# A change to a kernel

A Trainium2 kernel in raw Bass. Each change is traced through the code before it is run; then its result is given, and at the end why.

## The inputs

From the reference program:

~~~python
kernel_name = 'mk_cond_seq_d1_seqx_r2_8215a7'
~~~

The reference program's inputs, by name, type and shape:

~~~text
x: float32 [4, 1024, 512]
cond_1024: float32 [4, 512]
L0_cond_g1: float32 [1]
L0_cond_g2: float32 [1]
L0_cond_gq: float32 [1]
L0_cond_gk: float32 [1]
L0_cond_Wqkv: float32 [1536, 512]
L0_cond_bqkv: float32 [1536]
L0_cond_Wproj: float32 [512, 512]
L0_cond_bproj: float32 [512]
L0_cond_Wfc1: float32 [2048, 512]
L0_cond_bfc1: float32 [2048]
L0_cond_Wfc2: float32 [512, 2048]
L0_cond_bfc2: float32 [512]
L0_cond_Wada: float32 [3072, 512]
L0_cond_bada: float32 [3072]
~~~

## The kernel

This version passes the check below. Parts that the changes do not touch are left out, as marked.

~~~python
from contextlib import ExitStack
import concourse.bass as bass
from concourse import mybir
F32 = mybir.dt.float32
F32R = mybir.dt.float32r
ALU = mybir.AluOpType
ACT = mybir.ActivationFunctionType
P = 128
B, T, D = 4, 1024, 512
H, DH = 16, 32
FF = 4 * D
KT = D // P
HG = P // DH
NG = H // HG
CH = 512
NH = T // CH
NT = T // P
CT = CH // P
NC = B * NH
STEPS = NH * NT
BSTEPS = NG * STEPS
ADDS = NT - 1
NM = FF // P
RING = 3
EPS2 = 1e-24
LN_SCALE = 2.0 ** 16
LN_BIAS = 8 * 0.6931471805599453
NA_NOW = 2 * D // CH
NA_LATER = 6 * D // CH - NA_NOW
SAFE = 64.0
UNITS = (("k", 0), ("q", 0), ("k", 1), ("q", 1))
NU = len(UNITS)
BUNITS = NG * NU
def products(steps):
    return {steps * u + i: (u, i, steps) for u in range(NU) for i in range(steps)}
SLOW = [products(4)] * (NG - 2) + [products(3)]
SLOW_END = [{st: u for st, (u, i, steps) in t.items() if i == steps - 1} for t in SLOW]
FAST = {3: ("v", 0), 4: ("v", 1), 5: ("v", 2), 6: ("u", 0), 7: ("u", 1), 8: ("v", 3), 9: ("v", 4),
        10: ("u", 2), 11: ("u", 3), 12: ("v", 5), 13: ("v", 6), 14: ("v", 7)}
FAST_END = {s: x[1] for s, x in FAST.items() if x[0] == "u"}
FAST_V = {s: x[1] for s, x in FAST.items() if x[0] == "v"}
def later(table, steps):
    return {s + steps: x for s, x in table.items()}
def of_batch(slow, tight, fast):
    table = {}
    for g in range(NG):
        after = (slow, tight, fast)[max(0, g - NG + 3)]
        for st, u in later(SLOW_END[g] if g < NG - 1 else FAST_END, after).items():
            table[g * STEPS + st] = (0, g + 1, u) if g < NG - 1 else (1, 0, u)
    return {l % BSTEPS: (ahead - l // BSTEPS, g, u) for l, (ahead, g, u) in table.items()}
RAW, SUM, INV, FIN = of_batch(1, 1, 1), of_batch(3, 2, 2), of_batch(4, 3, 3), of_batch(5, 4, 4)
FAST_VOUT = later(FAST_V, 1)
FAST_STAT = {t - 1: t for t in range(NT)}
FAST_TURN = later(FAST_STAT, 1)
FAST_HOUT = later(FAST_STAT, 2)
FAST_SPLIT = later(FAST_STAT, 3)
AHEAD = 3
XS = 3
ROWS, COMPACT, INVERT, INVERTED, SPREAD, OUT = 1, 2, 4, 4, 5, 7
SEEN = HG * CH // P
def full(ap):
    return ap.bitcast(F32)
def build_setup(nc, small, dram, wq_hi, wq_lo):
    with ExitStack() as ctx:
        def sb(name, shape, dt=F32):
            return ctx.enter_context(nc.sbuf_tensor(name, shape, dt))
        def sem(name):
            return ctx.enter_context(nc.semaphore(name))
        NA = NA_NOW
# ... lines 70 to 79 left out
        pa = [ctx.enter_context(nc.psum_tensor(f"pa{n}", [P, CH], F32)) for n in range(NA)]
        c_in, bias_in, gain_in = sem("c_in"), sem("bias_in"), sem("gain_in")
        wada_in = [sem(f"wada_in{n}") for n in range(NA)]
# ... lines 83 to 88 left out
        def _(sp):
            sp.dma_start(cT[:], dram["cT"].rearrange("(k p) b -> p k b", p=P)).then_inc(c_in, 16)
            for n, g in enumerate(("g1", "g2", "gq", "gk")):
                sp.dma_start(gains[:, n:n + 1], dram[g].rearrange("(a n) -> a n", a=1).broadcast_to([P, 1])).then_inc(gain_in, 16)
            sp.dma_start(bada[:], dram["bada"][0:NA * CH].rearrange("(a n) -> a n", a=1).broadcast_to([B, NA * CH])).then_inc(bias_in, 16)
            for n in range(NA):
                sp.dma_start(wada[:, :, n * CH:(n + 1) * CH],
                             dram["wadaT"][:, n * CH:(n + 1) * CH].rearrange("(k p) n -> p k n", p=P)).then_inc(wada_in[n], 16)
            sp.wait_ge(ada_out, NA)
            sp.dma_start(dram["ada_b"], ada[:]).then_inc(ada_stored, 16)
            sp.wait_ge(ada_stored, 16)
        @block.gpsimd
        def _(pool):
            ident, bones = small["ident"], small["head_ones"]
            pool.memset(ident[:], 0.0).then_inc(zeroed, 1)
            pool.memset(bones[:], 0.0).then_inc(zeroed, 1)
            pool.memset(small["ones"][:], 1.0).then_inc(masks, 1)
            pool.memset(small["minus_half"][:], -0.5).then_inc(masks, 1)
            pool.memset(small["ln_bias"][:], LN_BIAS).then_inc(masks, 1)
            pool.wait_ge(zeroed, 2)
            pool.affine_select(out=ident[:], in_=ident[:], compare_op=ALU.not_equal, fill=1.0, base=0,
                               pattern=[[-1, P]], channel_multiplier=1).then_inc(masks, 1)
            for h in range(HG):
                r = slice(h * DH, (h + 1) * DH)
                pool.wait_ge(masks, 4 + h)
                pool.memset(bones[r, r], 1.0).then_inc(masks, 1)
        @block.scalar
        def _(act):
            for n in range(3):
                act.dma_start(wstage[:, :, n * D:(n + 1) * D],
                              dram["wqkvT"][:, n * D:(n + 1) * D].rearrange("(k p) n -> p k n", p=P)).then_inc(wqkv_in[n], 16)
            act.preload_act_table_set("natural_log_exp_and_others")
            act.wait_ge(c_in, 16)
            nc.scalar.activation(ce[:], cT[:], ACT.Exp, scale=-1.0).then_inc(exp_c, 1)
            for n in range(3):
                s = slice(n * D, (n + 1) * D)
                act.wait_ge(wqkv_in[n], 16)
                nc.scalar.activation(wq_hi[:, :, s], wstage[:, :, s], ACT.Copy).then_inc(high, 1)
        @block.tensor
        def _(pe):
            pe.wait_ge(silu_c, 1)
            for n in range(NA):
                pe.wait_ge(wada_in[n], 16)
                for k in range(KT):
                    mm = nc.tensor.matmul(pa[n][0:B, :], silu[:, k, :], wada[:, k, n * CH:(n + 1) * CH],
                                          start=(k == 0), stop=(k == KT - 1))
                mm.then_inc(ada_mm, 1)
        @block.vector
        def _(dve):
            dve.wait_ge(exp_c, 1)
            nc.vector.tensor_scalar(ce[:], ce[:], 1.0, None, ALU.add).then_inc(sig_c, 1)
            dve.wait_ge(sig_c, 1)
            nc.vector.reciprocal(cs[:], ce[:]).then_inc(sig_c, 1)
            dve.wait_ge(sig_c, 2)
            nc.vector.tensor_tensor(silu, cT[:], cs[:], ALU.mult).then_inc(silu_c, 1)
            dve.wait_ge(gain_in, 64)
            nc.vector.tensor_scalar(small["x_gain"][:], gains[:, 0:1], float(D) ** 0.5, None, ALU.mult).then_inc(gain_chain, 1)
            nc.vector.tensor_scalar(small["y_gain"][:], gains[:, 1:2], float(D) ** 0.5, None, ALU.mult).then_inc(gain_chain, 1)
            nc.vector.tensor_scalar(small["s_gain"][:], gains[:, 2:3], gains[:, 3:4], float(DH) ** 0.5,
                                    ALU.mult, ALU.mult).then_inc(gain_chain, 1)
            dve.wait_ge(gain_chain, 3)
            nc.vector.tensor_scalar(tmp[:, 0:1], small["s_gain"][:], -1.0, None, ALU.mult).then_inc(gain_chain, 1)
            dve.wait_ge(gain_chain, 4)
            nc.vector.tensor_tensor(tmp[:, 1:2], tmp[:, 0:1], small["s_gain"][:], ALU.max).then_inc(gain_chain, 1)
            dve.wait_ge(gain_chain, 5)
            nc.vector.tensor_scalar(tmp[:, 2:3], tmp[:, 1:2], -1.0, SAFE, ALU.mult, ALU.add).then_inc(gain_chain, 1)
            dve.wait_ge(gain_chain, 6)
            nc.vector.tensor_scalar(small["shift"][:], tmp[:, 2:3], 0.0, None, ALU.min).then_inc(gain_chain, 1)
            for n in range(3):
                s = slice(n * D, (n + 1) * D)
                dve.wait_ge(high, n + 1)
                nc.vector.tensor_tensor(wq_lo[:, :, s], wstage[:, :, s], full(wq_hi[:, :, s]), ALU.subtract).then_inc(low, 1)
            dve.wait_ge(bias_in, 16)
            for n in range(NA):
                dve.wait_ge(ada_mm, n + 1)
                s = slice(n * CH, (n + 1) * CH)
                nc.vector.tensor_tensor(ada[:, s], pa[n][0:B, :], bada[:, s], ALU.add).then_inc(ada_out, 1)
def build_attention(nc, small, dram, wq_hi, wq_lo):
    with ExitStack() as ctx:
        def sb(name, shape, dt=F32):
            return ctx.enter_context(nc.sbuf_tensor(name, shape, dt))
        def sem(name):
            return ctx.enter_context(nc.semaphore(name))
# ... lines 172 to 177 left out
        probs = [sb(f"probs{s}", [P, HG, CH]) for s in range(RING)]
        sums = sb("sums", [P, HG, CH])
# ... lines 180 to 196 left out
        scores = [ctx.enter_context(nc.psum_tensor(f"scores{p}", [P, 2, CH], F32)) for p in range(2)]
        pv = [ctx.enter_context(nc.psum_tensor(f"pv{h}", [P, CH], F32)) for h in range(NH)]
        gemm = ctx.enter_context(nc.psum_tensor("gemm", [P, CH], F32))
        aux = ctx.enter_context(nc.psum_tensor("aux", [P, CH], F32))
# ... lines 201 to 205 left out
        ADA_LOAD = {3 + 2 * i: i for i in range(NA_LATER)}
        ADA_MM, ADA_MADE, ADA_STORED = 12, 13, 14
# ... lines 208 to 218 left out
        qk_mm, exp_done, pv_mm = sem("qk_mm"), sem("exp_done"), sem("pv_mm")
        add_v, add_p = sem("add_v"), sem("add_p")
# ... lines 221 to 223 left out
        block = ctx.enter_context(nc.Block())
        def unit_no(b, g, u):
            return b * BUNITS + g * NU + u
        def half_no(b, g, h):
            return b * (NG * NH) + g * NH + h
        def step_no(b, g, st):
            return b * BSTEPS + g * STEPS + st
        def spread_no(b, hh):
            return b * (NG * NH - 1) + hh
        def ended_at(g, st, steps):
            l = g * STEPS + st - steps
            return l // NT - 1 if l >= NT and l % NT == 0 and (st < STEPS or steps >= NT) else None
        def adds_before(l):
            return ADDS * (l // NT) + max(1, l % NT)
        def unit_at(stage, b, g, st, more, alone):
            ahead, group, u = stage.get(g * STEPS + st, (None, None, None)) if st < STEPS else (None, None, None)
            if ahead is None or (ahead == 1 and not more) or (ahead == 0 and alone):
                return None
            return b + ahead, group, u
        def tile_at(table_fast, b, g, st, more):
            at = st - (NG - 1 - g) * STEPS
            return (b + 1, table_fast[at]) if more and at in table_fast else None
        def stages(attend, b_of_loop):
            for st in range(min(FAST_STAT), STEPS + 1):
                attend(-1, NG - 1, st, True, alone=True)
            with b_of_loop(0, B - 1) as b:
                for g in range(NG):
                    for st in range(STEPS):
                        attend(b, g, st, True)
                attend(b, NG - 1, STEPS, True)
            for g in range(NG):
                for st in range(STEPS):
                    attend(B - 1, g, st, False)
            attend(B - 1, NG - 1, STEPS, False)
        @block.sync
        def _(sp):
            def load_x(b, t):
                sp.wait_ge(turned, b * NT + max(0, t - XS + 1))
                sp.dma_start(xt[t % XS][:], dram["x"][b, t * P:(t + 1) * P, :]).then_inc(x_in[t % XS], 16)
            def step(b, g, st, more, alone=False):
                fin = unit_at(FIN, b, g, st, more, alone)
                t = tile_at(FAST_STAT, b, g, st, more)
                if (alone and st == min(FAST_STAT)) or (more and g == NG - 2 and st == STEPS - NT):
                    load_x(b + 1, 0)
                    sp.wait_ge(h_moved, (b + 1) * NT)
                    sp.dma_start(mod[:], dram["ada_b"][b + 1, 0:2 * D].rearrange("(j p) -> p j", p=P),
                                 allow_slow_non_contiguous=True).then_inc(mod_in, 16)
                    for k in range(1, XS - 1):
                        load_x(b + 1, k)
                if alone and st == min(FAST_STAT):
                    sp.dma_start(v_bias[:], dram["bqkv"][2 * D:3 * D].rearrange("(a n) -> a n", a=1).broadcast_to([P, D])).then_inc(const_in, 16)
                    sp.dma_start(qk_bias[:], dram["bqkT"]).then_inc(const_in, 16)
                if t and t[1] + XS - 1 < NT:
                    load_x(t[0], t[1] + XS - 1)
                hh = None if alone else ended_at(g, st, OUT)
                if hh is not None:
                    store_o(b, hh)
                if fin:
                    fb, fg, u = fin
                    which, half = UNITS[u]
                    n = unit_no(fb, fg, u)
                    scratch = dram["parts"][u]
                    sp.wait_ge(part_lo, n + 1)
                    sp.dma_start(scratch.rearrange("c p n -> p c n"), full(parts[:])).then_inc(parts_stored, 16)
                    sp.wait_ge(parts_stored, 16 * (n + 1))
                    src = scratch.rearrange("c (h d) n -> c d h n", h=HG)
                    if which == "k":
                        dst, got = k_stack[fg % 2][:, :, half * CH:(half + 1) * CH], k_in[fg % 2][half]
                        first_step = (fb * NG + fg - 1) * STEPS
                        if alone:
                            first_step = 0
                    else:
                        dst, got = q_stack[half], q_in[half]
                        if not alone:
                            sp.wait_ge(qk_mm, 2 * ((fb * NG + fg - 1) * STEPS + (half + 1) * NT))
                    if which == "k" and not alone:
                        sp.wait_ge(qk_mm, 2 * first_step)
                    for a in range(2):
                        for c in range(2):
                            r = slice((2 * a + c) * DH, (2 * a + c + 1) * DH)
                            part = a if which == "k" else c
                            sp.dma_start(full(dst[r]), src[part]).then_inc(got, 16)
                if not alone and st == STEPS:
                    store_o(b, NG * NH - 1)
                if alone and st == ADA_STORED:
                    sp.wait_ge(ada_made, NA_LATER)
                    for i, r in enumerate(ada_rows):
                        for h in range(NH):
                            sp.dma_start(dram["ada_c"].rearrange("(b h) n -> b h n", h=NH)[:, h, i * CH:(i + 1) * CH], o_out[r, :]).then_inc(ada_stored, 16)
            def store_o(b, hh):
                sp.wait_ge(o_done, b * NG * NH + hh + 1)
                sp.dma_start(dram["heads_out"][b * NH + hh % NH, (hh // NH) * P:(hh // NH + 1) * P, :], o_out[:]).then_inc(o_stored, 16)
            stages(step, sp.Fori)
            sp.wait_ge(o_stored, 16 * B * NG * NH)
            sp.wait_ge(ada_stored, 16 * NA_LATER * NH)
        @block.tensor
        def _(pe):
            def qk(b, g, st, p):
                half, j = st // NT, st % NT
                s = g % 2
                if p == 0:
                    if st == 0 or st == NT // 2:
                        pe.wait_ge(k_in[s][st // (NT // 2)], 64 * (2 * b + g // 2 + 1))
                    if st % NT == 0:
                        pe.wait_ge(q_in[half], 64 * (NG * b + g + 1))
                n = step_no(b, g, st)
                if st > 0 or g > 0:
                    pe.wait_ge(exp_done, 2 * (n - 1) + p + 1)
                else:
                    pe.wait_ge(exp_done, 2 * BSTEPS * b)
                for i in range(2):
                    h = 2 * p + i
                    mm = nc.tensor.matmul(scores[p][:, i, :], k_stack[s][:, h, j * P:(j + 1) * P], q_stack[half][:, h, :],
                                          start=True, stop=True)
                mm.then_inc(qk_mm, 1)
            def weigh(b, l):
                g, st = l // STEPS, l % STEPS
                half, j = st // NT, st % NT
                n = b * BSTEPS + l
                pe.wait_ge(exp_done, 2 * n + 2)
                if g == 0 and half == 0:
                    pe.wait_ge(v_copied, b * NT + j + 1)
                if j == 0:
                    pe.wait_ge(o_done, b * NG * NH + max(0, g * NH + half - NH + 1))
                for h in range(HG):
                    mm = nc.tensor.matmul(pv[half][h * DH:(h + 1) * DH, :], v_now[:, j, (g * HG + h) * DH:(g * HG + h + 1) * DH],
                                          probs[l % RING][:, h, :], start=(j == 0), stop=(j == NT - 1))
                mm.then_inc(pv_mm, 1)
            def row_sums(b, hh, waits):
                pe.wait_ge(add_v, (b * NG * NH + hh + 1) * ADDS)
                pe.wait_ge(add_p, (b * NG * NH + hh + 1) * ADDS)
                aux_wait(waits)
                for h in range(HG):
                    mm = nc.tensor.matmul(aux[h * DH:(h + 1) * DH, :], small["ones"][:], sums[:, h, :], start=True, stop=True)
                mm.then_inc(rs_mm, 1)
            def aux_wait(waits):
                for s, v in waits:
                    pe.wait_ge(s, v)
            def aux_before(b, g, st, more, alone, kind):
                first = g * STEPS + st + (kind == "turn")
                coming = [(l // BSTEPS + SUM[l % BSTEPS][0], *SUM[l % BSTEPS][1:]) for l in range(first, first + BSTEPS)
                          if l % BSTEPS in SUM]
                ahead, group, u = [x for x in coming if not (alone and x[0] == 0)][0]
                if not more and ahead > 0:
                    group, u = 0, 0
                done = [(ss_moved, unit_no(b + ahead, group, u))]
                done.append((h_moved, (b + 1) * NT + (sum(1 for s in FAST_TURN if s < st) if more and g == NG - 1 else 0)))
                if not alone:
                    l = g * STEPS + st
                    ended = sum(1 for m in range(NT + ROWS, l + 1, NT) if m < l or kind != "rows")
                    done.append((rows_moved, b * NG * NH + ended))
                return done
            def gemm_free(b, g, st):
                fast = g == NG - 1
                if fast:
                    pe.wait_ge(v_moved, (b + 1) * NT + sum(1 for s in FAST_V if s < st))
                    pe.wait_ge(raw_done, unit_no(b + 1, 0, 0) + sum(1 for s in FAST_END if s < st))
                else:
                    pe.wait_ge(v_moved, (b + 1) * NT)
                    pe.wait_ge(raw_done, unit_no(b, g + 1, SLOW[g][st][0]))
            def unit_products(b, g, u, lo, hi):
                which, half = UNITS[u]
# ... lines 386 to 393 left out
            def v_products(t, lo, hi):
                c = slice(t * P, (t + 1) * P)
                terms = [(h, w, k) for k in range(KT) for h, w in ((h_hi, wq_hi), (h_hi, wq_lo), (h_lo, wq_hi))]
                for n in range(lo, hi):
                    h, w, k = terms[n]
                    mm = nc.tensor.matmul(gemm[:], h[:, k, c], w[:, k, 2 * D:3 * D], start=(n == 0), stop=(n == len(terms) - 1))
                if hi == len(terms):
                    mm.then_inc(v_mm, 1)
            def fill(b, g, st, more, part, alone):
                N = 3 * KT
                if g < NG - 1 and st in SLOW[g]:
                    u, i, steps = SLOW[g][st]
                    if part == 0 and i == 0:
                        gemm_free(b, g, st)
                    lo, mid, hi = i * N // steps, i * N // steps + N // steps // 2, (i + 1) * N // steps
                    unit_products(b, g + 1, u, *((lo, mid) if part == 0 else (mid, hi)))
                if g == NG - 1 and more and st in FAST:
                    kind, x = FAST[st]
                    if part == 0:
                        gemm_free(b, g, st)
                        if kind == "v":
                            pe.wait_ge(lo_done, (b + 1) * NT + x + 1)
                        else:
                            pe.wait_ge(lo_done, (b + 1) * NT + (UNITS[x][1] + 1) * CT)
                    lo = part * N // 2
                    if kind == "v":
                        v_products(x, lo, lo + N // 2)
                    else:
                        unit_products(b + 1, 0, x, lo, lo + N // 2)
                if part == 1:
                    un = unit_at(SUM, b, g, st, more, alone)
                    if un:
                        pe.wait_ge(sq_done, unit_no(*un) + 1)
                        aux_wait(aux_before(b, g, st, more, alone, "squares"))
                        nc.tensor.matmul(aux[:], small["head_ones"][:], squares[:], start=True, stop=True).then_inc(ss_mm, 1)
                    t = tile_at(FAST_TURN, b, g, st, more)
                    if t:
                        pe.wait_ge(x_normed, t[0] * NT + t[1] + 1)
                        aux_wait(aux_before(b, g, st, more, alone, "turn"))
                        for k in range(KT):
                            mm = nc.tensor.transpose(aux[:, k * P:(k + 1) * P], xt[t[1] % XS][:, k * P:(k + 1) * P], small["ident"][:])
                        mm.then_inc(turned, 1)
            def step(b, g, st, more, alone=False):
                l = g * STEPS + st
                if alone:
                    fill(b, g, st, more, 0, True)
                    fill(b, g, st, more, 1, True)
                    if st == ADA_MM:
                        for k in range(KT):
                            for i, r in enumerate(ada_rows):
                                if k == 0:
                                    pe.wait_ge(ada_w_in[i], 16)
                                mm = nc.tensor.matmul(scores[0][r, 0, :], silu[:, k, :], ada_w[i][:, k, :], start=(k == 0), stop=(k == KT - 1))
                        mm.then_inc(ada_mm, 1)
                    if st == STEPS:
                        pe.wait_ge(ada_made, NA_LATER)
                    return
                if st == STEPS:
                    weigh(b, l - 1)
                    row_sums(b, NG * NH - 1, aux_before(b, g, st, more, False, "rows"))
                    return
                qk(b, g, st, 0)
                if l > NT and l % NT == ROWS:
                    row_sums(b, l // NT - 1, aux_before(b, g, st, more, False, "rows"))
                fill(b, g, st, more, 0, False)
                qk(b, g, st, 1)
                fill(b, g, st, more, 1, False)
                if l > 0:
                    weigh(b, l - 1)
            stages(step, pe.Fori)
        @block.scalar
        def _(act):
            act.preload_act_table_set("natural_log_exp_and_others")
            def step(b, g, st, more, alone=False):
                l = g * STEPS + st
                if alone and st in ADA_LOAD:
                    i = ADA_LOAD[st]
                    cols = slice((NA_NOW + i) * CH, (NA_NOW + i + 1) * CH)
                    act.dma_start(ada_w[i], dram["wadaT"][:, cols].rearrange("(k p) n -> p k n", p=P)).then_inc(ada_w_in[i], 16)
                    act.dma_start(inverse[ada_rows[i], :], dram["bada"][cols].rearrange("(a n) -> a n", a=1).broadcast_to([B, CH])).then_inc(ada_bias_in, 16)
                if alone and st == STEPS:
                    act.wait_ge(ada_made, NA_LATER)
                t = tile_at(FAST_SPLIT, b, g, st, more)
                if t:
                    act.wait_ge(h_moved, t[0] * NT + t[1] + 1)
                    nc.scalar.activation(h_hi[:, :, t[1] * P:(t[1] + 1) * P], h_full[:], ACT.Copy).then_inc(hi_done, 1)
                for p in range(2):
                    if not alone and st < STEPS:
                        if l >= RING:
                            if p == 0:
                                act.wait_ge(pv_mm, b * BSTEPS + l - RING + 1)
                                act.wait_ge(add_v, b * NG * NH * ADDS + adds_before(l - RING))
                            else:
                                act.wait_ge(add_p, b * NG * NH * ADDS + adds_before(l - RING))
                        elif l == 0:
                            act.wait_ge(pv_mm, b * BSTEPS)
                            act.wait_ge(add_v, b * NG * NH * ADDS)
                            act.wait_ge(add_p, b * NG * NH * ADDS)
                        act.wait_ge(qk_mm, 2 * step_no(b, g, st) + p + 1)
                        nc.scalar.activation(probs[l % RING][:, 2 * p:2 * p + 2, :], scores[p][:], ACT.Exp,
                                             bias=small["shift"][:]).then_inc(exp_done, 1)
                hh = None if alone else ended_at(g, st, ROWS)
                if hh is not None:
                    n = b * NG * NH + hh
                    act.wait_ge(rs_mm, n + 1)
                    act.wait_ge(o_done, n)
                    nc.scalar.activation(inverse[:], aux[:], ACT.Copy).then_inc(rows_moved, 1)
                    act.wait_ge(rows_moved, n + 1)
                    act.dma_start(dram["rows"], inverse[0:P:DH, :]).then_inc(rows_stored, 16)
                hh = None if alone else ended_at(g, st, COMPACT)
                if hh is not None:
                    act.wait_ge(rows_stored, 16 * (spread_no(b, hh) + 1))
                    act.dma_start(compact[:], dram["rows"].rearrange("h (r n) -> (h r) n", n=SEEN)).then_inc(compact_in, 16)
                hh = None if alone else ended_at(g, st, INVERTED)
                if hh is not None:
                    act.wait_ge(inverted, spread_no(b, hh) + 1)
                    act.dma_start(dram["inverse"].rearrange("h (r n) -> (h r) n", n=SEEN), compact[:]).then_inc(inverse_stored, 16)
                hh = None if alone else ended_at(g, st, SPREAD)
                if hh is not None:
                    act.wait_ge(inverse_stored, 16 * (spread_no(b, hh) + 1))
                    for h in range(HG):
                        act.dma_start(inverse[h * DH:(h + 1) * DH, :], dram["inverse"][h:h + 1, :].broadcast_to([DH, CH])).then_inc(inverse_in, 16)
                un = unit_at(INV, b, g, st, more, alone)
                if un:
                    n = unit_no(*un)
                    act.wait_ge(ss_moved, n + 1)
                    nc.scalar.activation(norms[:], norms[:], ACT.Ln, scale=LN_SCALE).then_inc(ln_done, 1)
                    act.wait_ge(ln_done, n + 1)
                    nc.scalar.activation(norms[:], norms[:], ACT.Exp, scale=-0.5, bias=small["ln_bias"][:]).then_inc(norm_done, 1)
            stages(step, act.Fori)
        @block.gpsimd
        def _(pool):
            def add(b, l):
                j = l % NT
                hh = b * NG * NH + l // NT
                if j == 0:
                    return
                pool.wait_ge(exp_done, 2 * (b * BSTEPS + l) + 2)
                if j == 1:
                    pool.wait_ge(rs_mm, hh)
                    a = probs[(l - 1) % RING][:, 2:4, :]
                else:
                    pool.wait_ge(add_p, hh * ADDS + j - 1)
                    a = sums[:, 2:4, :]
                nc.gpsimd.tensor_tensor(sums[:, 2:4, :], a, probs[l % RING][:, 2:4, :], ALU.add).then_inc(add_p, 1)
            def step(b, g, st, more, alone=False):
                l = g * STEPS + st
                t = tile_at(FAST_SPLIT, b, g, st, more)
                if t:
                    c = slice(t[1] * P, (t[1] + 1) * P)
                    pool.wait_ge(hi_done, t[0] * NT + t[1] + 1)
                    nc.gpsimd.tensor_tensor(h_lo[:, :, c], h_full[:], full(h_hi[:, :, c]), ALU.subtract).then_inc(lo_done, 1)
                if not alone and l > 0:
                    add(b, l - 1)
                t = tile_at(FAST_STAT, b, g, st, more)
                if t:
                    n, k = t[0] * NT + t[1], t[1]
                    pool.wait_ge(stat_clamped, n + 1)
                    nc.gpsimd.tensor_tensor(x_inv[:, k:k + 1], x_sqc[:, k:k + 1], small["minus_half"][:, 0:1], ALU.pow).then_inc(inv_done, 1)
                un = unit_at(RAW, b, g, st, more, alone)
                if un:
                    n, r = unit_no(*un), raw[un[2] % 2]
                    pool.wait_ge(raw_done, n + 1)
                    pool.wait_ge(ss_mm, n)
                    nc.gpsimd.tensor_tensor(squares[:], r[:], r[:], ALU.mult).then_inc(sq_done, 1)
            stages(step, pool.Fori)
        @block.vector
        def _(dve):
            def add(b, l):
                j = l % NT
                hh = b * NG * NH + l // NT
                if j == 0:
                    return
                dve.wait_ge(exp_done, 2 * (b * BSTEPS + l) + 1)
                if j == 1:
                    dve.wait_ge(rs_mm, hh)
                    a = probs[(l - 1) % RING][:, 0:2, :]
                else:
                    dve.wait_ge(add_v, hh * ADDS + j - 1)
                    a = sums[:, 0:2, :]
                nc.vector.tensor_tensor(sums[:, 0:2, :], a, probs[l % RING][:, 0:2, :], ALU.add).then_inc(add_v, 1)
            def output(b, hh):
                n = b * NG * NH + hh
                if hh == 0:
                    dve.wait_ge(ada_stored, 16 * NA_LATER * NH)
                if hh < NG * NH - 1:
                    dve.wait_ge(inverse_in, 16 * HG * (spread_no(b, hh) + 1))
                else:
                    dve.wait_ge(rs_mm, n + 1)
                    dve.wait_ge(o_done, n)
                    nc.vector.reciprocal(inverse[:], aux[:]).then_inc(rows_moved, 1)
                    dve.wait_ge(rows_moved, n + 1)
                dve.wait_ge(pv_mm, b * BSTEPS + (hh + 1) * NT)
                dve.wait_ge(o_stored, 16 * n)
                nc.vector.tensor_tensor(o_out[:], pv[hh % NH][:], inverse[:], ALU.mult).then_inc(o_done, 1)
            def invert(b, hh):
                dve.wait_ge(compact_in, 16 * (spread_no(b, hh) + 1))
                nc.vector.reciprocal(compact[:], compact[:]).then_inc(inverted, 1)
            def raw_out(un, alone):
                n = unit_no(*un)
                which, _ = UNITS[un[2]]
                col = (0 if which == "q" else NG) + un[1]
                dve.wait_ge(unit_mm, n + 1)
                if not alone or un[2] >= 2:
                    dve.wait_ge(part_lo, n - 1)
                nc.vector.tensor_scalar(raw[un[2] % 2][:], gemm[:], qk_bias[:, col:col + 1], None, ALU.add).then_inc(raw_done, 1)
            def v_out(b, t):
                dve.wait_ge(v_mm, b * NT + t + 1)
                if t == 0:
                    dve.wait_ge(const_in, 32)
                dve.wait_ge(v_copied, b * NT)
                nc.vector.tensor_tensor(v_next[:, t, :], gemm[:], v_bias[:], ALU.add).then_inc(v_moved, 1)
            def statistics(b, t):
                n = b * NT + t
                dve.wait_ge(x_in[t % XS], 16 * (b * len(range(t % XS, NT, XS)) + t // XS + 1))
                dve.wait_ge(stat_clamped, n)
                nc.vector.tensor_tensor_reduce(unused[:], xt[t % XS][:], xt[t % XS][:], 1.0, 0.0, ALU.mult, ALU.add,
                                               x_sq[:, t:t + 1]).then_inc(stat, 1)
                dve.wait_ge(stat, n + 1)
                nc.vector.tensor_scalar(x_sqc[:, t:t + 1], x_sq[:, t:t + 1], EPS2, None, ALU.max).then_inc(stat_clamped, 1)
            def normalise(b, t):
                dve.wait_ge(inv_done, b * NT + t + 1)
                nc.vector.tensor_scalar(xt[t % XS][:], xt[t % XS][:], x_inv[:, t:t + 1], small["x_gain"][:],
                                        ALU.mult, ALU.mult).then_inc(x_normed, 1)
            def h_out(b, t):
                n = b * NT + t
                if t == 0:
                    dve.wait_ge(mod_in, 16 * (b + 1))
                    dve.wait_ge(h_moved, n)
                    nc.vector.tensor_scalar(scale1[:], mod[:, KT:2 * KT], 1.0, None, ALU.add).then_inc(mod_ready, 1)
                dve.wait_ge(turned, n + 1)
                dve.wait_ge(mod_ready, b + 1)
                dve.wait_ge(lo_done, n)
                for k in range(KT):
                    mv = nc.vector.tensor_scalar(h_full[:, k, :], aux[:, k * P:(k + 1) * P], scale1[:, k:k + 1],
                                                 mod[:, k:k + 1], ALU.mult, ALU.add)
                mv.then_inc(h_moved, 1)
            def sums_out(un):
                dve.wait_ge(ss_mm, unit_no(*un) + 1)
                dve.wait_ge(normed, unit_no(*un))
                nc.vector.tensor_scalar(norms[:], aux[:], EPS2, None, ALU.max).then_inc(ss_moved, 1)
# ... lines 635 to 644 left out
            def step(b, g, st, more, alone=False):
                l = g * STEPS + st
                if not alone and l < NT - AHEAD:
                    take_v(b, l + AHEAD)
                raw_u = unit_at(RAW, b, g, st, more, alone)
                sum_u = unit_at(INV, b, g, st, more, alone)
                fin_u = unit_at(FIN, b, g, st, more, alone)
                fin_first = fin_u and raw_u and (raw_u[2] - fin_u[2]) % 2 == 0
                fin_second = fin_u and sum_u and not fin_first
                if fin_first:
                    make_parts(fin_u)
                if raw_u:
                    raw_out(raw_u, alone)
                t = tile_at(FAST_VOUT, b, g, st, more)
                if t:
                    v_out(*t)
                t = tile_at(FAST_TURN, b, g, st, more)
                if t:
                    normalise(*t)
                if fin_second:
                    make_parts(fin_u)
                if not alone and ended_at(g, st, OUT) is not None:
                    output(b, ended_at(g, st, OUT))
                if not alone and ended_at(g, st, INVERT) is not None:
                    invert(b, ended_at(g, st, INVERT))
                if sum_u:
                    sums_out(sum_u)
                t = tile_at(FAST_HOUT, b, g, st, more)
                if t:
                    h_out(*t)
                if not alone and l > 0:
                    add(b, l - 1)
                t = tile_at(FAST_STAT, b, g, st, more)
                if t:
                    statistics(*t)
                if fin_u and not fin_first and not fin_second:
                    make_parts(fin_u)
                if alone and st == ADA_MADE:
                    dve.wait_ge(ada_mm, 1)
                    dve.wait_ge(ada_bias_in, 16 * NA_LATER)
                    for r in ada_rows:
                        nc.vector.tensor_tensor(o_out[r, :], scores[0][r, 0, :], inverse[r, :], ALU.add).then_inc(ada_made, 1)
                if st == STEPS and more:
                    dve.wait_ge(pv_mm, (b + 1) * BSTEPS)
                    for j in range(AHEAD):
                        take_v(b + 1, j)
                if not alone and st == STEPS:
                    output(b, NG * NH - 1)
            def take_v(b, j):
                dve.wait_ge(v_moved, b * NT + j + 1)
                nc.vector.tensor_copy(v_now[:, j, :], v_next[:, j, :]).then_inc(v_copied, 1)
            stages(step, dve.Fori)
def build_mlp(nc, small, dram):
    with ExitStack() as ctx:
        def sb(name, shape, dt=F32):
            return ctx.enter_context(nc.sbuf_tensor(name, shape, dt))
        def sem(name):
            return ctx.enter_context(nc.semaphore(name))
# ... lines 703 to 708 left out
        heads = [sb(f"heads{s}", [P, KT, P]) for s in range(2)]
# ... lines 710 to 726 left out
        acc = [ctx.enter_context(nc.psum_tensor(f"acc{t}", [P, D], F32)) for t in range(CT)]
        up = [ctx.enter_context(nc.psum_tensor(f"up{s}", [P, CH], F32)) for s in range(2)]
        proj = ctx.enter_context(nc.psum_tensor("proj", [P, D], F32))
        turn = ctx.enter_context(nc.psum_tensor("turn", [P, KT * P], F32))
# ... lines 731 to 750 left out
        NW = len(pieces)
        EARLY = 2 * len(stage)
        LATE = len(stage) - CT
        slot = [n % len(stage) if n < EARLY else CT + (n - EARLY) % LATE for n in range(NW)]
        turn_of = [slot[:n].count(slot[n]) for n in range(NW)]
        before = [max([k for k in range(n) if slot[k] == slot[n]], default=None) for n in range(NW)]
        def piece(parts_of, which):
            w, a, b = parts_of
            if w is w1:
                return w[which][:, :, a * P:(a + 1) * P]
            return w[which][:, b, :]
        def piece_shape(n, ap):
            return ap.rearrange("p (k m) -> p k m", k=KT) if pieces[n][0] is w1 else ap
        SPLIT = {2 + 3 * t: t for t in range(CT)}
        PROJ = {3 + 3 * t: t for t in range(CT)}
        MAKE = {4 + 3 * t: t for t in range(CT)}
        NORM = 13
        BIAS = 2
        LAG = 2
        def turn_bank(c, t, k):
            if isinstance(c, int) and c == 0:
                return acc[t] if k < KT // 2 else (up[0], up[1], proj, turn)[t]
            return turn
        def late(m):
            return range(EARLY + LATE * m, min(NW, EARLY + LATE * (m + 1)))
        def nothing(*_):
            pass
# ... lines 778 to 796 left out
        def _(sp):
            def load_heads(c, t, tile, signal):
                sp.dma_start(tile, dram["heads_out"][c, :, t * P:(t + 1) * P].rearrange("(k p) n -> p k n", p=P)).then_inc(signal, 16)
            def load_x(c, t, tile, signal):
                sp.dma_start(tile, dram["x"].rearrange("b (h n) d -> (b h) n d", h=NH)[c, t * P:(t + 1) * P, :]).then_inc(signal, 16)
            def load_gate(c):
                sp.dma_start(gate1[:], dram["ada_c"][bass.ts(c, 1), 0:D].broadcast_to([P, D])).then_inc(gate1_in, 16)
            def load_mod(c):
                sp.dma_start(mod[:], dram["ada_c"][c, D:3 * D].rearrange("(j p) -> p j", p=P),
                             allow_slow_non_contiguous=True).then_inc(mod_in, 16)
            def first():
                for t in range(CT):
                    load_heads(0, t, heads_first[t], heads_first_in[t])
                    if t == 0:
                        sp.dma_start(p_bias[:], dram["bproj"].rearrange("(a n) -> a n", a=1).broadcast_to([P, D])).then_inc(p_bias_in, 16)
                        load_gate(0)
                    load_x(0, t, x_first[t], x_first_in[t])
                load_mod(0)
                sp.dma_start(f1_bias[:], dram["bfc1T"]).then_inc(const_in, 16)
                sp.dma_start(f2_bias[:], dram["bfc2"].rearrange("(a n) -> a n", a=1).broadcast_to([P, D])).then_inc(const_in, 16)
            def prepare(c, m):
                if m == 0:
                    sp.wait_ge(y_done, CT * c)
                    load_gate(c)
                    sp.wait_ge(z_hi, CT * c)
                    load_mod(c)
                if m + 1 in SPLIT:
                    t = SPLIT[m + 1]
                    sp.wait_ge(heads_lo, CT * c + max(0, t - 1))
                    load_heads(c, t, heads[t % 2][:], heads_in[t % 2])
                    sp.wait_ge(y_done, CT * c + t)
                    load_x(c, t, x_tile[:], x_in)
            def mlp(c, m):
                if m == 0:
                    sp.wait_ge(out_done, CT * c)
                    sp.wait_ge(bias_gated, c)
                    sp.dma_start(gate2[:], dram["ada_c"][bass.ts(c, 1), 3 * D:4 * D].broadcast_to([P, D])).then_inc(gate2_in, 16)
            def finish(c, t):
                sp.wait_ge(out_done, CT * c + t + 1)
                sp.dma_start(dram["out"].rearrange("b (h n) d -> (b h) n d", h=NH)[c, t * P:(t + 1) * P, :],
                             result[t % 2][:]).then_inc(out_stored[t % 2], 16)
            chunks(first, prepare, nothing, mlp, finish, sp.Fori)
            for s in range(2):
                sp.wait_ge(out_stored[s], 16 * NC * CT // 2)
        @block.scalar
        def _(act):
            w_dram = {id(wp): dram["wprojT"], id(w1): dram["wfc1T"], id(w2): dram["wfc2T"]}
            def load(n):
                w, a, b = pieces[n]
                src = w_dram[id(w)].rearrange("(k p) n -> p k n", p=P)
                src = src[:, :, a * P:(a + 1) * P] if w is w1 else src[:, b, :]
                if before[n] is not None:
                    act.wait_ge(w_low, before[n] + 1)
                act.dma_start(piece_shape(n, stage[slot[n]]), src).then_inc(w_in[slot[n]], 16)
            def split_high(n):
                act.wait_ge(w_in[slot[n]], 16 * (turn_of[n] + 1))
                nc.scalar.activation(piece(pieces[n], 0), piece_shape(n, stage[slot[n]]), ACT.Copy).then_inc(w_high, 1)
# ... lines 854 to 906 left out
        def _(pool):
            def first():
                gated = y_next[:, CT - 1, :]
                for t in range(CT):
                    r = slice(t * P, (t + 1) * P)
                    pool.wait_ge(heads_hi, t + 1)
                    nc.gpsimd.tensor_tensor(z[1][:, :, r], heads_first[t], full(z[0][:, :, r]), ALU.subtract).then_inc(heads_lo, 1)
                    if t == 0:
                        pool.wait_ge(p_bias_in, 16)
                        pool.wait_ge(gate1_in, 16)
                        nc.gpsimd.tensor_tensor(gated, gate1[:], p_bias[:], ALU.mult).then_inc(proj_bias_gated, 1)
                        pool.wait_ge(proj_bias_gated, 1)
                    pool.wait_ge(x_first_in[t], 16)
                    nc.gpsimd.tensor_tensor(x_first[t], x_first[t], gated, ALU.add).then_inc(x_biased, 1)
                prepare(0, NORM)
                for t in range(CT):
                    turn_tile(0, t)
                pool.wait_ge(const_in, 32)
            def prepare(c, m):
                if m == NORM:
                    pool.wait_ge(y_clamped, c + 1)
                    nc.gpsimd.tensor_tensor(y_inv[:], y_sqc[:], small["minus_half"][:, 0:CT], ALU.pow).then_inc(y_inverse, 1)
            def turn_tile(c, t):
                r = slice(t * P, (t + 1) * P)
                pool.wait_ge(z_hi, CT * c + t + 1)
                nc.gpsimd.tensor_tensor(z[1][:, :, r], z_full[t % 2][:], full(z[0][:, :, r]), ALU.subtract).then_inc(z_lo, 1)
            def mlp(c, m):
                if m == BIAS:
                    pool.wait_ge(gate2_in, 16 * (c + 1))
                    nc.gpsimd.tensor_tensor(gated_bias[:], gate2[:], f2_bias[:], ALU.mult).then_inc(bias_gated, 1)
                if BIAS < m <= BIAS + CT:
                    t = m - BIAS - 1
                    pool.wait_ge(bias_gated, c + 1)
                    pool.wait_ge(y_taken, c + 1)
                    nc.gpsimd.tensor_tensor(y[:, t, :], y[:, t, :], gated_bias[:], ALU.add).then_inc(y_biased, 1)
                pool.wait_ge(act_hi, NM * c + m + 1)
                nc.gpsimd.tensor_tensor(act_parts[m % 2][:, 1, :], act_full[m % 2][:], full(act_parts[m % 2][:, 0, :]), ALU.subtract).then_inc(act_lo, 1)
            chunks(first, prepare, turn_tile, mlp, nothing, pool.Fori)
        @block.tensor
# ... lines 946 to 957 left out
            def turn_tile(c, t):
                pe.wait_ge(y_normed, CT * c + t + 1)
                if not (isinstance(c, int) and c == 0):
                    pe.wait_ge(z_moved, CT * c + t)
                for k in range(KT):
                    mm = nc.tensor.transpose(turn_bank(c, t, k)[:, k * P:(k + 1) * P], y_norm[t % 2][:, k * P:(k + 1) * P], small["ident"][:])
                mm.then_inc(turned, 1)
# ... lines 965 to 1027 left out
        def _(dve):
            def split_low(n):
                dve.wait_ge(w_high, n + 1)
                nc.vector.tensor_tensor(piece(pieces[n], 1), piece_shape(n, stage[slot[n]]), full(piece(pieces[n], 0)),
                                        ALU.subtract).then_inc(w_low, 1)
            def make_y(c, t):
# ... lines 1034 to 1036 left out
                dve.wait_ge(y_taken, c)
                nc.vector.tensor_tensor(yt, proj[:], p_bias[:], ALU.add).then_inc(proj_moved, 1)
                if t == 0:
                    dve.wait_ge(gate1_in, 16 * (c + 1))
# ... lines 1041 to 1043 left out
                dve.wait_ge(x_in, 16 * (n + 1 - CT))
                nc.vector.tensor_tensor(yt, yt, x_tile[:], ALU.add).then_inc(y_done, 1)
                square(c, t)
            def square(c, t):
                n = CT * c + t
                yt = y_next[:, t, :]
                dve.wait_ge(y_done, n + 1)
                dve.wait_ge(y_stat, n)
                dve.wait_ge(y_clamped, c)
                nc.vector.tensor_tensor_reduce(y_norm[t % 2][:], yt, yt, 1.0, 0.0, ALU.mult, ALU.add, y_sq[:, t:t + 1]).then_inc(y_stat, 1)
            def prepare(c, m):
                if m in SPLIT:
# ... lines 1056 to 1058 left out
                    dve.wait_ge(proj_mm, n)
                    nc.vector.tensor_copy(heads_parts[:, 0, :, :], heads[t % 2][:]).then_inc(heads_hi, 1)
                    dve.wait_ge(heads_hi, n + 1)
                    nc.vector.tensor_tensor(heads_parts[:, 1, :, :], heads[t % 2][:], full(heads_parts[:, 0, :, :]), ALU.subtract).then_inc(heads_lo, 1)
                if m in MAKE:
                    make_y(c, MAKE[m])
                if m == NORM:
                    clamp(c)
            def clamp(c):
                dve.wait_ge(y_stat, CT * (c + 1))
                dve.wait_ge(y_inverse, c)
                dve.wait_ge(z_hi, CT * c)
                nc.vector.tensor_scalar(y_sqc[:], y_sq[:], EPS2, None, ALU.max).then_inc(y_clamped, 1)
                dve.wait_ge(mod_in, 16 * (c + 1))
                nc.vector.tensor_scalar(scale1[:], mod[:, KT:2 * KT], 1.0, None, ALU.add).then_inc(mod_ready, 1)
            def normalise(c, t):
                nc.vector.tensor_scalar(y_norm[t % 2][:], y_next[:, t, :], y_inv[:, t:t + 1], small["y_gain"][:],
                                        ALU.mult, ALU.mult).then_inc(y_normed, 1)
# ... lines 1077 to 1091 left out
            def take_over(c):
                dve.wait_ge(out_done, CT * (c + 1))
                nc.vector.tensor_copy(y[:], y_next[:]).then_inc(y_taken, 1)
            def mlp(c, m):
                if isinstance(c, int) and c == 0:
                    for n in late(m):
                        split_low(n)
# ... lines 1099 to 1132 left out
def program(nc, x, cT, wadaT, bada, wqkvT, bqkv, bqkT, wprojT, bproj, wfc1T, bfc1T, wfc2T, bfc2, g1, g2, gq, gk, out):
    dram = dict(x=x, cT=cT, wadaT=wadaT, bada=bada, wqkvT=wqkvT, bqkv=bqkv, bqkT=bqkT, wprojT=wprojT, bproj=bproj,
                wfc1T=wfc1T, bfc1T=bfc1T, wfc2T=wfc2T, bfc2=bfc2, g1=g1, g2=g2, gq=gq, gk=gk, out=out)
    dram["ada_b"] = nc.dram_tensor("ada_b", [B, NA_NOW * CH], F32, kind="Internal").ap()
    dram["ada_c"] = nc.dram_tensor("ada_c", [NC, NA_LATER * CH], F32, kind="Internal").ap()
    dram["parts"] = nc.dram_tensor("parts_scratch", [NU, 2, P, CH], F32, kind="Internal").ap()
    dram["rows"] = nc.dram_tensor("rows_scratch", [HG, CH], F32, kind="Internal").ap()
    dram["inverse"] = nc.dram_tensor("inverse_scratch", [HG, CH], F32, kind="Internal").ap()
    dram["heads_out"] = nc.dram_tensor("heads_out", [NC, D, CH], F32, kind="Internal").ap()
    with ExitStack() as ctx:
        small = {}
        for name, cols in (("ident", P), ("head_ones", P), ("ones", DH), ("minus_half", CT), ("ln_bias", 1), ("shift", 1),
                           ("silu", KT * B), ("x_gain", 1), ("y_gain", 1), ("s_gain", 1)):
            small[name] = ctx.enter_context(nc.sbuf_tensor(name, [P, cols], F32))
        with ExitStack() as weights:
            wq_hi = weights.enter_context(nc.sbuf_tensor("wqkv_hi", [P, KT, 3 * D], F32R))
            wq_lo = weights.enter_context(nc.sbuf_tensor("wqkv_lo", [P, KT, 3 * D], F32R))
# ... lines 1150 to 1152 left out
def kernel(x, cond_1024, L0_cond_g1, L0_cond_g2, L0_cond_gq, L0_cond_gk, L0_cond_Wqkv, L0_cond_bqkv, L0_cond_Wproj,
# ... lines 1154 to 1157 left out
    def turned(a):
        return np.ascontiguousarray(np.asarray(a).T)
# ... lines 1160 to 1170 left out
    args = [nc.dram_tensor(f"in_{n}", a.shape, mybir.dt.from_np(a.dtype), kind="ExternalInput").ap() for n, a in arrays.items()]
    args.append(nc.dram_tensor("out", (B, T, D), F32, kind="ExternalOutput").ap())
# ... lines 1173 to 1176 left out
~~~

## The check

Each version is built for the chip and then run in the instruction-level simulator with its race detector on. The run must end, and the outputs must be finite and agree with the reference within bounds. A version can fail by a data race, a semaphore race, a deadlock, NaN or inf, wrong values, a read of memory that it has not written, or a refusal by the build. The simulator fills memory that was never written with NaN and refuses most reads of bytes that still belong to an earlier tile.

## Change 1, to the kernel above

~~~diff
--- before.py
+++ after.py
@@ -31,9 +31,9 @@
 UNITS = (("k", 0), ("q", 0), ("k", 1), ("q", 1))
 NU = len(UNITS)
 BUNITS = NG * NU
-def products(steps):
-    return {steps * u + i: (u, i, steps) for u in range(NU) for i in range(steps)}
-SLOW = [products(4)] * (NG - 2) + [products(3)]
+def products(*steps):
+    return {sum(steps[:u]) + i: (u, i, steps[u]) for u in range(NU) for i in range(steps[u])}
+SLOW = [products(4, 4, 4, 4)] * (NG - 2) + [products(3, 3, 3, 3)]
 SLOW_END = [{st: u for st, (u, i, steps) in t.items() if i == steps - 1} for t in SLOW]
 FAST = {3: ("v", 0), 4: ("v", 1), 5: ("v", 2), 6: ("u", 0), 7: ("u", 1), 8: ("v", 3), 9: ("v", 4),
         10: ("u", 2), 11: ("u", 3), 12: ("v", 5), 13: ("v", 6), 14: ("v", 7)}
@@ -114,12 +114,16 @@
                 pool.memset(bones[r, r], 1.0).then_inc(masks, 1)
         @block.scalar
         def _(act):
-            for n in range(3):
+            def load(n):
                 act.dma_start(wstage[:, :, n * D:(n + 1) * D],
                               dram["wqkvT"][:, n * D:(n + 1) * D].rearrange("(k p) n -> p k n", p=P)).then_inc(wqkv_in[n], 16)
+            load(0)
             act.preload_act_table_set("natural_log_exp_and_others")
             act.wait_ge(c_in, 16)
             nc.scalar.activation(ce[:], cT[:], ACT.Exp, scale=-1.0).then_inc(exp_c, 1)
+            act.wait_ge(wada_in[0], 16)
+            load(1)
+            load(2)
             for n in range(3):
                 s = slice(n * D, (n + 1) * D)
                 act.wait_ge(wqkv_in[n], 16)
@@ -233,6 +237,10 @@
         def ended_at(g, st, steps):
             l = g * STEPS + st - steps
             return l // NT - 1 if l >= NT and l % NT == 0 and (st < STEPS or steps >= NT) else None
+        def heads_of(engine, b, l):
+            last = isinstance(b, int) and b == B - 1 and l // STEPS == NG - 1
+            split = 3 if last else 2
+            return slice(0, split) if engine == "vector" else slice(split, HG)
         def adds_before(l):
             return ADDS * (l // NT) + max(1, l % NT)
         def unit_at(stage, b, g, st, more, alone):
@@ -453,10 +461,10 @@
                     row_sums(b, NG * NH - 1, aux_before(b, g, st, more, False, "rows"))
                     return
                 qk(b, g, st, 0)
+                fill(b, g, st, more, 0, False)
+                qk(b, g, st, 1)
                 if l > NT and l % NT == ROWS:
                     row_sums(b, l // NT - 1, aux_before(b, g, st, more, False, "rows"))
-                fill(b, g, st, more, 0, False)
-                qk(b, g, st, 1)
                 fill(b, g, st, more, 1, False)
                 if l > 0:
                     weigh(b, l - 1)
@@ -525,17 +533,18 @@
         def _(pool):
             def add(b, l):
                 j = l % NT
+                heads = heads_of("gpsimd", b, l)
                 hh = b * NG * NH + l // NT
                 if j == 0:
                     return
                 pool.wait_ge(exp_done, 2 * (b * BSTEPS + l) + 2)
                 if j == 1:
                     pool.wait_ge(rs_mm, hh)
-                    a = probs[(l - 1) % RING][:, 2:4, :]
+                    a = probs[(l - 1) % RING][:, heads, :]
                 else:
                     pool.wait_ge(add_p, hh * ADDS + j - 1)
-                    a = sums[:, 2:4, :]
-                nc.gpsimd.tensor_tensor(sums[:, 2:4, :], a, probs[l % RING][:, 2:4, :], ALU.add).then_inc(add_p, 1)
+                    a = sums[:, heads, :]
+                nc.gpsimd.tensor_tensor(sums[:, heads, :], a, probs[l % RING][:, heads, :], ALU.add).then_inc(add_p, 1)
             def step(b, g, st, more, alone=False):
                 l = g * STEPS + st
                 t = tile_at(FAST_SPLIT, b, g, st, more)
@@ -561,17 +570,18 @@
         def _(dve):
             def add(b, l):
                 j = l % NT
+                heads = heads_of("vector", b, l)
                 hh = b * NG * NH + l // NT
                 if j == 0:
                     return
-                dve.wait_ge(exp_done, 2 * (b * BSTEPS + l) + 1)
+                dve.wait_ge(exp_done, 2 * (b * BSTEPS + l) + (heads.stop + 1) // 2)
                 if j == 1:
                     dve.wait_ge(rs_mm, hh)
-                    a = probs[(l - 1) % RING][:, 0:2, :]
+                    a = probs[(l - 1) % RING][:, heads, :]
                 else:
                     dve.wait_ge(add_v, hh * ADDS + j - 1)
-                    a = sums[:, 0:2, :]
-                nc.vector.tensor_tensor(sums[:, 0:2, :], a, probs[l % RING][:, 0:2, :], ALU.add).then_inc(add_v, 1)
+                    a = sums[:, heads, :]
+                nc.vector.tensor_tensor(sums[:, heads, :], a, probs[l % RING][:, heads, :], ALU.add).then_inc(add_v, 1)
             def output(b, hh):
                 n = b * NG * NH + hh
                 if hh == 0:
@@ -669,11 +679,11 @@
                     invert(b, ended_at(g, st, INVERT))
                 if sum_u:
                     sums_out(sum_u)
+                if not alone and l > 0:
+                    add(b, l - 1)
                 t = tile_at(FAST_HOUT, b, g, st, more)
                 if t:
                     h_out(*t)
-                if not alone and l > 0:
-                    add(b, l - 1)
                 t = tile_at(FAST_STAT, b, g, st, more)
                 if t:
                     statistics(*t)
~~~

### Trace

1. Hunks in order.
 - `products(*steps)`: build-time tables `SLOW`, `SLOW_END`.
 - Setup ACT: load 0 stays first; loads 1 and 2 move behind `wait_ge(wada_in[0], 16)`. Touches `wstage`, `wqkv_in`.
 - `heads_of`: new split, 2/2 or 3/1 heads.
 - PE step: `row_sums` moves behind `fill(...0...)` and `qk(...1)`, before `fill(...1...)`. Touches `aux`, `sums`, `rs_mm`.
 - Pool `add`: slices come from `heads`.
 - DVE `add`: the same, with a new `exp_done` threshold.
 - DVE step: `add` moves ahead of `h_out`.

2. Constants: NT=8, NH=2, STEPS=16, NG=4, BSTEPS=64, ADDS=7, RING=3. For `products(4,4,4,4)`, u=2, i=1 gives key 8+1=9 and value (2,1,4); the old form gave 4*2+1=9 and the same value. For threes, u=3, i=2 gives 11 and (3,2,3), again equal. The third field is `steps[u]`, an integer, so `i == steps - 1` still works. The tables are identical.

3. Can the setup wait hang? `wada_in[0]` is raised by one SP DMA, which sits behind DMAs with no wait on ACT. SP first waits at `ada_out`, after issuing all of them. ACT issues the `exp_c` activation before the new wait, so the DVE's silu chain is not held. DVE's `high` waits need `wqkv_in[n]`, which loads 1 and 2 still raise, each on its own semaphore. The `high` activation for n still waits for 16, and the Trainium skill states that only the full 16 means all data landed. The `wstage` allocation is left out; the same three column ranges are written, each before its only printed readers. Closed.

4. Where does the 3/1 split apply? `isinstance(b, int)` with b=3 holds only in the unrolled last batch of `stages`; the loop's `b` covers 0 to 2. `l // STEPS == 3` gives l=48..63, row groups hh=6 and 7. `add` receives l-1 as its `l`, so its j and the split use the same index. Trip l=48: j=0, return. Trip 49: j=1 reads probs of 48 and 49, both in this range. No row group changes its split midway.

5. Is head 2 ready for the DVE? Exps p=0 and p=1 cover heads 0:2 and 2:4. With stop=3 the threshold is 2*(b*64+l)+(4//2), which is +2: both exps of step l. With stop=2 it is 3//2=1, the old value. The preceding step's probs are covered by the count, as ACT issues its exps in order. Closed by `(heads.stop + 1) // 2`.

6. Does ACT overwrite head 2 in the ring while DVE still reads it? The p=1 exp waits only `add_p` at its own place, and head 2 now belongs to `add_v`. Take l=51, slot 0, last holding step 48. At p=0 ACT already waited `add_v >= ...+adds_before(48)` = 7*6+1=43 within the batch, which is the j=1 add reading 48. The p=1 exp follows that wait on the same ACT stream. For l=52, `adds_before(49)`=43 likewise covers the add reading 49. For l=63, `adds_before(60)`=49+4=53, the j=4 add of hh=7. Head 2 is protected by the p=0 wait. PE's read is covered by `pv_mm`, also waited at p=0.

7. Does head 2 of `sums` change owner safely? Its last Pool write is in hh=5. `row_sums(5)` waits both add counts in full, then raises `rs_mm`; DVE's j=1 add for hh=6 waits `rs_mm >= b*8+6`, i.e. row_sums 0..5 done. That orders both Pool's write and PE's read before DVE's write. Later DVE adds wait `add_v` at j-1. Row sums 6 and 7 wait 7 adds from each engine, and each engine still makes 7. Operands are SBUF, [128,3,512] and [128,1,512], full partitions, legal for both engines. Closed.

8. Does the `row_sums` move form a cycle? At l=8k+1 it waits adds of l-2, made in DVE/Pool step l-1. What now precedes it is `fill` part 0 and `qk` p=1. `qk` p=1 waits `exp_done` of step l-1; ACT's exp there waits adds of l-4, already possible. The slow fill that takes `gemm_free` at such a step is g=2, st=9: it needs units 0..2 raw; unit 2 ended at st=8, and DVE's `raw_out` runs at st=9 early in the step. Its wait `part_lo >= n-1` concerns unit 0, finished at st=6. DVE's preceding step ends with add j=7, which does not wait for this row sum. The j=1 add that needs it comes at DVE step l+1.

9. In g=3, st=9 is ("v",4): part 0 needs `v_moved` for tile 3, moved by DVE at st=9 before its add, and `lo_done` for tile 4, split at st=6. At st=1 there is no FAST fill. No cycle in either.

10. Is `aux` still ordered? Part 0 fills write `gemm`, not `aux`; both `aux` users in `fill` are under `part == 1`, still behind `row_sums`. So the counts in `aux_before` keep their meaning: "turn" includes the current row through `rows_moved`. ACT copies `aux` after the step's two exps, which now need only matmuls issued before `row_sums`. `qk` writes `scores`, another bank.

11. DVE order: does an add now block an `h_out` that its producers need? At g=3, st=1 `row_sums` waits `h_moved` for tile 0, made at DVE st=1; the add ahead of it has j=0 and returns. At st=2 the j=1 add waits `rs_mm` from PE st=1, which needs only tile 0. At st=8, `h_out(7)` follows the j=7 add, which waits exps of the previous step. Those need ACT's split at st=7, of tile 5, moved by DVE at st=6. PE's fill at st=7 needs tiles 0..3 only. Every dependency points to an earlier DVE step.

12. `h_out` still waits `turned` and `lo_done`, and `statistics` still follows it. `h_out` and `add` share no bytes: `aux`, `h_full` against `sums`, `probs`. `make_parts` and `unit_products` are partly left out, and their call order is unaltered.

13. The riskiest access is DVE's read of head 2 against ACT's p=1 rewrite; the `add_v` wait issued at p=0 on ACT closes it. The moved `row_sums` and `add` show no cycle. The forecast is a pass.

Verdict before the run: it passes the check (chance of passing: 92 in 100).

### Result

The version passed the check.

## Why change 1 passed

A near version deadlocked:

~~~text
DeadlockException: Deadlock detected!
simulate(): machine quiescent with 14 timeline(s) still parked — deadlock:
  Core 0: PE waits for ACT, ACT waits for PE.
  The program has branches, so an instruction said to be still to come may never run.
  Core 0: PE is stuck at I-2365 (Matmult, kernel.py:442): rows_moved (Sem167) is 5 and must be >= 6. ACT I-4224 (Activation, kernel.py:508) adds 1 on each pass of its loop, and ACT is stuck in that loop at I-5061; 15 more instructions would add to it.
[cut]
~~~

From that version to this one:

~~~diff
--- before.py
+++ after.py
@@ -464,7 +464,7 @@
                 fill(b, g, st, more, 0, False)
                 qk(b, g, st, 1)
-                fill(b, g, st, more, 1, False)
                 if l > NT and l % NT == ROWS:
                     row_sums(b, l // NT - 1, aux_before(b, g, st, more, False, "rows"))
+                fill(b, g, st, more, 1, False)
                 if l > 0:
                     weigh(b, l - 1)
@@ -680,9 +680,9 @@
                 if sum_u:
                     sums_out(sum_u)
+                if not alone and l > 0:
+                    add(b, l - 1)
                 t = tile_at(FAST_HOUT, b, g, st, more)
                 if t:
                     h_out(*t)
-                if not alone and l > 0:
-                    add(b, l - 1)
                 t = tile_at(FAST_STAT, b, g, st, more)
                 if t:
~~~

The weak place is the moved `row_sums`. In `aux_before`, `ended` counts the current row group for "turn" and "squares" through `m < l or kind != "rows"`. At l=49 (g=3, st=1) the marks 9, 17, 25, 33, 41 and 49 give 6. So the tile 1 transpose in `fill` part 1 needs `rows_moved` 6. ACT raises that only after `rs_mm`, which `row_sums(b, 5, ...)` supplies.

The passing order issues `row_sums` and only then `fill(b, g, st, more, 1, False)`. The near version had them the other way round: PE parked on `rows_moved` "is 5 and must be >= 6" before issuing the matmuls that ACT needed. ACT's stop at I-5061 is likely its `rs_mm` wait. Earlier l%8==1 steps hold no part 1 user of `aux`, which fits the stop at 6.

Moving `row_sums` behind `fill` part 0 and `qk` p=1 is harmless: they write `gemm` and `scores`, and ACT's two exps precede its copy of `aux`. The rule, that an in-order queue must not wait on a result of its own later instruction, comes from the code and the message.

The 3/1 split holds because ACT waits `add_v` at p=0, before the p=1 exp overwrites head 2.

On a chip. No chip run of this version is shown, and a pass in the simulator leaves that open.

The trace in hindsight. The forecast was right. Step 10 decided it: both part 1 users of `aux` stay "behind `row_sums`", the order the near version lost.

One claim in step 11 is false and one is loose. "needs only tile 0" is right about the tiles, though that `row_sums` also waits `add_v`, `add_p`, `ss_moved` and `rows_moved`. "PE's fill at st=7 needs tiles 0..3 only" is false: that is its part 0; part 1 turns tile 7 and waits `h_moved` for tiles 0..6. The conclusion stands, since `qk` p=1 of st=7 precedes that part.

The pass settles the cycle doubts of steps 8, 9 and 11 in the simulator. Steps 3 and 12 touched left-out lines (`wstage` allocation, `make_parts`, `unit_products`) and said so.

To carry over. When a producer on an in-order engine queue is moved past other work, evaluate the waits of everything it now follows: here a count that includes the current row group must not be waited for before `row_sums` of that group is issued.
